# A change to a kernel

A Trainium2 kernel in raw Bass. Each change is traced through the code before it is run; then its result is given, and at the end why.

## The inputs

From the reference program:

~~~python
kernel_name = 'mk_gps_d2_gnn_r16_e6b60b'
~~~

The reference program's inputs, by name, type and shape:

~~~text
x: float32 [6250, 256]
src: int32 [100000]
dst: int32 [100000]
edge_attr_10: float32 [100000, 10]
edge_attr_4: float32 [100000, 4]
L0_gnn_W1: float32 [256, 1024]
L0_gnn_b1: float32 [1024]
L0_gnn_gamma: float32 [1024]
L0_gnn_beta: float32 [1024]
L0_gnn_W2: float32 [1024, 256]
L0_gnn_b2: float32 [256]
L0_mix_w_norm1: float32 [256]
L0_mix_w_qkv: float32 [256, 768]
L0_mix_w_out: float32 [256, 256]
L0_mix_b_out: float32 [256]
L0_mix_w_norm2: float32 [256]
L0_ffn_router_w1: float32 [256, 128]
L0_ffn_router_b1: float32 [128]
L0_ffn_router_w2: float32 [128, 6]
L0_ffn_router_b2: float32 [6]
L0_ffn_expert_w1: float32 [6, 256, 256]
L0_ffn_expert_b1: float32 [6, 256]
L0_ffn_expert_w2: float32 [6, 256, 256]
L0_ffn_expert_b2: float32 [6, 256]
L0_ffn_expert_w3: float32 [6, 256, 256]
L0_ffn_expert_b3: float32 [6, 256]
L1_gnn_w_00_0: float32 [64, 64]
L1_gnn_w_11_0: float32 [64, 64]
L1_gnn_w_01_1: float32 [64, 64]
L1_gnn_w_10_1: float32 [64, 64]
L1_gnn_fc_w1: float32 [10, 64]
L1_gnn_fc_w2: float32 [64, 1]
L1_mix_Wqkv: float32 [1536, 256]
L1_mix_Wout: float32 [256, 512]
L1_mix_bout: float32 [256]
L1_ffn_Wr: float32 [256, 8]
L1_ffn_br: float32 [8]
L1_ffn_W1: float32 [8, 256, 512]
L1_ffn_b1: float32 [8, 512]
L1_ffn_W2: float32 [8, 512, 256]
L1_ffn_b2: float32 [8, 256]
L1_ffn_gamma: float32 [256]
L1_ffn_beta: float32 [256]
~~~

## The kernel

This version passes the check below. Parts that the changes do not touch are left out, as marked.

~~~python
from contextlib import ExitStack
import concourse.bass as bass
from concourse import mybir
F32 = mybir.dt.float32
I32 = mybir.dt.int32
U32 = mybir.dt.uint32
ALU = mybir.AluOpType
ACT = mybir.ActivationFunctionType
AX = mybir.AxisListType.X
ds = bass.ds
N, D, E = 6250, 256, 100000
P = 128
TN = 125
# ... lines 14 to 18 left out
GE = 2 * TN
NG = E // GE
RR = 100
RU = E // RR
ST = RU // TN
# ... lines 24 to 27 left out
H1, HD1 = 8, 64
# ... lines 29 to 34 left out
    def done(self, ins, name):
        assert self.names[self.at % len(self.names)] == name, (self.names, self.at, name)
        self.at += 1
        ins.then_inc(self.sem, 1)
    def wait(self, eng, i, name):
        value = i * len(self.names) + self.names.index(name) + 1
        if not isinstance(value, int) or value > 0:
            eng.wait_ge(self.sem, value)
# ... lines 43 to 47 left out
    def wait(self, eng, u, h):
        value = 16 * self.per * (h + 1)
        if not isinstance(value, int) or value > 0:
            eng.wait_ge(self.sems[u], value)
def pipeline(eng, n, stages, unroll=2):
    deepest = max(lag for _, lag in stages)
    steps = n + deepest
    first = deepest + unroll
    def one(s, k=None):
        for fn, lag in stages:
            i = s - lag
            if k is not None:
                fn(k * unroll + i, i % unroll, k + i // unroll)
            elif 0 <= i < n:
                fn(i, i % unroll, i // unroll)
# ... lines 63 to 73 left out
def gps_kernel(nc, A, out):
# ... lines 75 to 90 left out
        def sb(self, name, shape, dt=F32):
            return self.ctx.enter_context(nc.sbuf_tensor(f"{self.name}_{name}", shape, dt))
# ... lines 93 to 95 left out
        def steps(self, name, *names):
            return Steps(self.sem(name), *names)
        def landing(self, name, slots, per=1):
            return Landing([self.sem(f"{name}{u}") for u in range(slots)], per)
    def sb(name, shape, dt=F32):
        return top.enter_context(nc.sbuf_tensor(name, shape, dt))
# ... lines 102 to 107 left out
    with top:
# ... lines 109 to 112 left out
        neg_half = sb("neg_half", [P, 16])
# ... lines 114 to 128 left out
        idx_d = scratch("idx_d", (P, RR * ST), I32)
# ... lines 130 to 132 left out
        base_d = scratch("base_d", (1, NG), I32)
        flag_d = scratch("flag_d", (1, 1), I32)
# ... lines 135 to 137 left out
        s_held = {engine: sem(f"held_{engine}") for engine in ("DVE", "PE", "Pool")}
        with nc.Block() as block:
            @block.gpsimd
            def _(e):
# ... lines 142 to 145 left out
                e.memset(neg_half[:, :], -0.5).then_inc(s_const, 1)
# ... lines 147 to 155 left out
        with Phase("p0") as ph:
            raw_i = ph.sb("raw_i", [RR, 2, RU], I32)
            raw_f = ph.sb("raw_f", [RR, 2, RU])
            idx = ph.sb("idx", [TN, RR, ST], I32)
            dst = ph.sb("dst", [TN, NG, 2])
            base = ph.sb("base", [TN, NG])
            base_i = ph.sb("base_i", [1, NG], I32)
            rel = ph.sb("rel", [TN, NG, 2])
            ok = ph.sb("ok", [TN, NG, 2])
            left = ph.sb("left", [TN, NG, 2])
            bad = ph.sb("bad", [TN, 1])
            flag = ph.sb("flag", [1, 1], I32)
            s_in, s_f, s_t, s_c, s_b, s_x, s_g, s_out = (ph.sem(n) for n in
                                                         ("in", "f", "t", "c", "b", "x", "g", "out"))
            with nc.Block() as block:
                @block.sync
                def _(e):
                    for k, name in enumerate(("src", "dst")):
                        e.dma_start(raw_i[:, k, :], A[name].rearrange("(r u) -> r u", u=RU)).then_inc(s_in, 16)
                    e.wait_ge(s_x, 1)
                    e.dma_start(idx_d[0:TN, :], idx[:, :, :].rearrange("p r s -> p (r s)")).then_inc(s_out, 16)
                    e.dma_start(rel_d[0:TN, :], rel[:, :, :].rearrange("p g j -> p (g j)")).then_inc(s_out, 16)
                    e.dma_start(left_d[0:TN, :], left[:, :, :].rearrange("p g j -> p (g j)")).then_inc(s_out, 16)
                    e.dma_start(base_d[:, :], base_i[:, :]).then_inc(s_out, 16)
                    e.dma_start(flag_d[:, :], flag[:, :]).then_inc(s_out, 16)
                    e.wait_ge(s_out, 5 * 16)
                @block.tensor
                def _(e):
                    e.wait_ge(s_f, 2)
                    for k in range(2):
                        for s in range(ST):
                            at = (s % 4) * RR
                            mm = e.transpose(ps[0:TN, 2 * k + s // 4, at:at + RR],
                                             raw_f[:, k, s * TN:(s + 1) * TN], ident[0:RR, 0:RR])
                    mm.then_inc(s_t, 1)
                    e.wait_ge(s_c, 4)
                    e.matmul(ps[0:TN, 4, 0:NG], ones[0:1, 0:TN], dst[0:1, :, 0],
                             start=True, stop=True).then_inc(s_b, 1)
                    e.wait_ge(s_g, 1)
                    e.matmul(ps[0:1, 5, 0:1], bad[:, :], ones[0:TN, 0:1], start=True, stop=True).then_inc(s_b, 1)
                @block.vector
                def _(e):
                    e.wait_ge(s_in, 32)
                    for k in range(2):
                        e.tensor_copy(raw_f[:, k, :], raw_i[:, k, :]).then_inc(s_f, 1)
                    e.wait_ge(s_t, 1)
                    for k, to in enumerate((idx[:, :, :], dst[:, :, :].rearrange("p (r q) j -> p r (q j)", r=RR))):
                        for b in range(2):
                            e.tensor_copy(to[:, :, 4 * b:4 * b + 4],
                                          ps[0:TN, 2 * k + b, 0:4 * RR].rearrange("p (s r) -> p r s", s=4))\
                             .then_inc(s_c, 1)
                    box = [0]
                    s_v = ph.sem("v")
                    def step(ins):
                        chained(e, ins, s_v, box)
                    e.wait_ge(s_b, 1)
                    step(e.tensor_scalar(base[:, :], ps[0:TN, 4, 0:NG], 0.0, float(N), ALU.max, ALU.min))
                    step(e.tensor_copy(base_i[:, :], base[0:1, :]))
                    e.wait_ge(s_c, 4)
                    wide = base[:, :].unsqueeze(2).broadcast_to([TN, NG, 2])
                    step(e.tensor_tensor(rel[:, :, :], dst[:, :, :], wide, ALU.subtract))
                    step(e.tensor_scalar(left[:, :, :], rel[:, :, :], 0.0, None, ALU.is_ge))
                    step(e.scalar_tensor_tensor(ok[:, :, :], rel[:, :, :], float(WIN), left[:, :, :],
                                                ALU.is_lt, ALU.mult))
                    step(e.scalar_tensor_tensor(rel[:, :, :], rel[:, :, :], 1.0, ok[:, :, :], ALU.add, ALU.mult))
                    step(e.tensor_scalar(rel[:, :, :], rel[:, :, :], -1.0, None, ALU.add))
                    step(e.tensor_scalar(ok[:, :, :], ok[:, :, :], -1.0, 1.0, ALU.mult, ALU.add))
                    e.tensor_reduce(bad[:, :], ok[:, :, :].rearrange("p g j -> p (g j)"), AX, ALU.add).then_inc(s_g, 1)
                    step(e.scalar_tensor_tensor(left[:, :, :], dst[:, :, :], 1.0, ok[:, :, :], ALU.add, ALU.mult))
                    step(e.tensor_scalar(left[:, :, :], left[:, :, :], -1.0, None, ALU.add))
                    e.wait_ge(s_b, 2)
                    step(e.tensor_copy(flag[:, :], ps[0:1, 5, 0:1]))
                    e.sem_inc(s_x, 1)
        class Rider:
            def __init__(self, period, end=None, **stages):
                self.period, self.end, self.stages = period, end, stages
            def on(self, e, engine, turn):
                def every(fn):
                    def stage(i, u, h):
                        if u % self.period == 0:
                            fn(e, h * (turn // self.period) + u // self.period, u // self.period, h)
                    return stage
                return [(every(fn), lag) for fn, lag in self.stages.get(engine, ())]
        def sum_edges(name, rows_d, weighted, add, riders=()):
            UG = 4
            TURN = 4 * UG if riders else 2 * UG
            def groups(e, engine, stages):
# ... lines 243 to 250 stand in the diff
            parts = 4 if weighted else 1
            with Phase(name) as ph:
                idx = ph.sb("idx", [TN, RR, ST], I32)
# ... lines 254 to 260 stand in the diff
                    wt = ph.sb("wt", [TN, NG, 2, 4])
                    hotw = ph.sb("hotw", [TN, HS, 2, 4, WIN])
                start = ph.sb("start", [TN, 1])
# ... lines 264 to 270 stand in the diff
                def make_hot(e, pair, u):
                    return e.tensor_tensor(hot[:, u, :, :],
                                           iota[0:TN, 0:width].unsqueeze(1).broadcast_to([TN, 2, width]),
                                           pair.unsqueeze(2).broadcast_to([TN, 2, width]), ALU.is_equal)
                def make_weighted(e, w_pair, u):
                    return [e.tensor_tensor(hotw[:, u, j, :, :],
                                            hot[:, u, j, :].unsqueeze(1).broadcast_to([TN, 4, WIN]),
                                            w_pair[:, j, :].unsqueeze(2).broadcast_to([TN, 4, WIN]), ALU.mult)
                            for j in range(2)]
                def sums(e, b, u, slot):
                    for c in range(DC):
                        for j in range(2):
                            lhs = got[:, slot + j, c * P:(c + 1) * P]
                            if weighted:
                                at, n = (0, 4 * WIN) if c == 0 else (4 * WIN, 3 * WIN)
                                rhs = hotw[:, u, j, :, :].rearrange("p k w -> p (k w)")[:, c * WIN:4 * WIN]
                            else:
                                at, n, rhs = c * P, P, hot[:, u, j, :]
                            mm = e.matmul(ps[:, b, at:at + n], lhs, rhs, start=(j == 0), stop=(j == 1))
                    return mm
                with nc.Block() as block:
                    @block.sync
                    def _(e):
                        loads = [(idx[:, :, :].rearrange("p r s -> p (r s)"), idx_d[0:TN, :]),
                                 (rel[:, :, :].rearrange("p g j -> p (g j)"), rel_d[0:TN, :]),
                                 (base[:, :], base_d), (flag[:, :], flag_d)]
                        if weighted:
                            loads.append((wt[:, :, :, :].rearrange("p g j k -> p (g j k)"), w_d[0:TN, :]))
                        for dst, src in loads:
                            e.dma_start(dst, src).then_inc(s_in, 16)
                        e.wait_ge(s_in, 16 * len(loads))
                        groups(e, "sync", [])
                        for rider in riders:
                            if rider.end:
                                rider.end(e)
                        if not weighted:
                            e.dma_start(w1[:, :, :], chunked(A["L0_gnn_W1"])).then_inc(s_w1, 16)
                    @block.scalar
                    def _(e):
                        groups(e, "scalar", [])
                    @block.gpsimd
                    def _(e):
# ... lines 313 to 329 stand in the diff
                        e.wait_ge(s_in, 16 * (4 + weighted))
                        def prepare(i, u, h):
                            summed.wait(e, i - HS, "sums")
                            ready.done(make_hot(e, rel[:, ds(i, 1), :].rearrange("p g j -> p (g j)"), u % HS), "hot")
                            if weighted:
                                ready.wait(e, i, "hot")
                                both = make_weighted(e, wt[:, ds(i, 1), :, :].rearrange("p g j k -> p (g j) k"), u % HS)
                                ready.done(both[1], "hotw")
                        def accumulate(i, u, h):
                            at = e.value_load(base[0:1, ds(i, 1)], min_val=0, max_val=N)
                            summed.wait(e, i, "sums")
                            added.wait(e, i - 1, "add")
                            added.done(add(e, at, u % BANKS), "add")
                        groups(e, "vector", [(prepare, 0), (accumulate, HS - 1)])
                    @block.tensor
                    def _(e):
                        def group(i, u, h):
                            slot = 2 * (u % UG)
                            landed.wait(e, slot, h)
                            landed.wait(e, slot + 1, h)
                            ready.wait(e, i, "hotw" if weighted else "hot")
                            added.wait(e, i - BANKS, "add")
                            summed.done(sums(e, u % BANKS, u % HS, slot), "sums")
                        groups(e, "tensor", [(group, 0)])
                NW = (N + WIN - 1) // WIN
                s_l, s_rows, s_hot, s_sum, s_add = (ph.sem(n) for n in ("l", "rows", "hot", "sum", "add"))
                s_idx, s_pe, s_dve, s_chain = (ph.sem(n) for n in ("idx", "go_pe", "go_dve", "chain"))
                with nc.Block() as block:
                    @block.sync
                    def _(e):
                        e.dma_start(rel[:, :, :].rearrange("p g j -> p (g j)"), left_d[0:TN, :]).then_inc(s_l, 16)
                        e.wait_ge(s_l, 16)
                    @block.gpsimd
                    def _(e):
                        some = e.value_load(flag[0:1, 0:1], min_val=0, max_val=E)
# ... lines 365 to 375 stand in the diff
                                    e.sem_clear(s)
                                e.sem_inc(s_pe, 1)
                                e.sem_inc(s_dve, 1)
                    @block.tensor
                    def _(e):
                        some = e.value_load(flag[0:1, 0:1], min_val=0, max_val=E)
                        with e.If(some > 0):
                            with e.Fori(0, NG) as g:
                                e.wait_ge(s_rows, g * 32 + 32)
                                e.sem_inc(s_held["PE"], 1)
                                with e.Fori(0, NW) as w:
                                    e.wait_ge(s_add, w + 1)
                                    e.wait_ge(s_hot, w + 1)
                                    sums(e, 0, 0, 0).then_inc(s_sum, 1)
                                e.wait_ge(s_pe, 1)
                                e.sem_clear(s_pe)
                    @block.vector
                    def _(e):
                        e.wait_ge(s_l, 16)
                        some = e.value_load(flag[0:1, 0:1], min_val=0, max_val=E)
                        links = 3 if weighted else 2
                        with e.If(some > 0):
                            with e.Fori(0, NG) as g:
                                e.memset(start[:, :], -float(WIN)).then_inc(s_chain, 1)
                                with e.Fori(0, NW) as w:
                                    e.wait_ge(s_chain, w * links + 1)
                                    e.tensor_scalar(start[:, :], start[:, :], float(WIN), None, ALU.add)\
                                     .then_inc(s_chain, 1)
                                    e.wait_ge(s_chain, w * links + 2)
                                    e.tensor_scalar(off[:, :], rel[:, ds(g, 1), :].rearrange("p g j -> p (g j)"),
                                                    start[:, 0:1], None, ALU.subtract).then_inc(s_chain, 1)
                                    e.wait_ge(s_chain, w * links + 3)
                                    ins = make_hot(e, off[:, :], 0)
                                    if weighted:
                                        ins.then_inc(s_chain, 1)
                                        e.wait_ge(s_chain, w * links + 4)
                                        ins = make_weighted(
                                            e, wt[:, ds(g, 1), :, :].rearrange("p g j k -> p (g j) k"), 0)[1]
                                    ins.then_inc(s_hot, 1)
                                    e.wait_ge(s_sum, w + 1)
                                    add(e, w * WIN, 0).then_inc(s_add, 1)
                                e.wait_ge(s_dve, 1)
                                e.sem_clear(s_dve)
        with Phase("p1") as ph:
            qT = ph.sb("qT", [P, DC, N])
            kv_acc = ph.sb("kv_acc", [P, DC * P + DC * HD0])
            inner = Phase("p1a")
            xin = inner.sb("xin", [TN, 2, 2, D])
            st = inner.sb("st", [TN, 2, 2, 6])
            mv = inner.sb("mv", [TN, 2, 2, 2])
            pre = inner.sb("pre", [TN, 2, 2, 2])
            rs = inner.sb("rs", [TN, 2, 2, 2])
            xn = inner.sb("xn", [TN, 2, 2, D])
            xr = inner.sb("xr", [TN, 2, 2, D])
            xrT = inner.sb("xrT", [P, 2, DC, BN])
            wqkv = inner.sb("wqkv", [P, DC, 3 * D])
            wn1 = inner.sb("wn1", [P, DC])
            ek = inner.sb("ek", [TN, 2, D])
            rk = inner.sb("rk", [TN, 2, D])
            k1 = inner.sb("k1", [TN, 2, 2, D])
            v1 = inner.sb("v1", [TN, 2, 2, D])
            eq = inner.sb("eq", [P, DC, BN])
            rq = inner.sb("rq", [P, DC, BN])
            s_w = inner.sem("w")
            s_ws = inner.sem("ws")
            x_in = inner.landing("x", 2)
            xn_out = inner.landing("xn", 2)
            stats = inner.steps("stats", "stats0", "stats1", "aggr0", "aggr1", "pre0", "pre1")
            root = inner.steps("root", "root")
            norm = inner.steps("norm", "xn0", "xn1", "xr0", "xr1")
            turn = inner.steps("turn", "xnT", "xrT")
            copied = inner.steps("copied", "cols", "xrT")
            proj = inner.steps("proj", "k", "q")
            acts = inner.steps("acts", "ek", "rk", "v", "eq", "rq")
            feat = inner.steps("feat", "k", "q")
            kvs = inner.steps("kvs", "kv")
            accd = inner.steps("accd", "acc")
            s_z = inner.sem("z")
            with nc.Block() as block:
                @block.sync
# ... lines 456 to 469 left out
                def _(e):
                    def roots(i, u, h):
                        stats.wait(e, i, "pre1")
                        norm.wait(e, i - 2, "xr1")
                        root.done(e.tensor_tensor(rs[:, u, :, :], pre[:, u, :, :],
                                                  neg_half[0:TN, 0:4].rearrange("p (a b) -> p a b", a=2),
                                                  ALU.pow), "root")
                    pipeline(e, NB, [(roots, 0)])
                @block.vector
                def _(e):
# ... lines 480 to 484 left out
                    def stage_stats(i, u, h):
# ... lines 486 to 493 left out
                        root.wait(e, i - 2, "root")
# ... lines 495 to 498 left out
                    def stage_norm(i, u, h):
                        root.wait(e, i, "root")
                        turn.wait(e, i - 2, "xrT")
                        xn_out.wait(e, u, h - 1)
                        for k, dst in enumerate((xn, xr)):
                            for t in range(2):
                                norm.done(e.tensor_scalar(dst[:, u, t, :], xin[:, u, t, :],
                                                          mv[:, u, t, 0:1], rs[:, u, t, k:k + 1],
# ... lines 507 to 662 left out
            def attention():
# ... lines 664 to 666 left out
                zs = inner.steps("zs", "eps", "inv", "qz")
# ... lines 668 to 671 left out
                roots2 = inner.steps("roots", "root")
# ... lines 673 to 691 left out
                def divide(e, i, u, h):
# ... lines 693 to 697 left out
                    zs.done(e.reciprocal(den[:, u, :, :], den[:, u, :, :]), "inv")
                    zs.wait(e, i, "inv")
# ... lines 700 to 712 left out
                def square(e, i, u, h):
# ... lines 714 to 720 left out
                def root(e, i, u, h):
                    msq.wait(e, i, "ms")
                    roots2.done(e.tensor_tensor(rr[:, u:u + 1], ss[:, u:u + 1], neg_half[0:TN, 0:1], ALU.pow), "root")
                def finish(e, i, u, h):
# ... lines 725 to 728 left out
                    roots2.wait(e, i, "root")
                    fin.done(e.scalar_tensor_tensor(hh[:, u, :], hw[:, u, :], rr[:, u:u + 1], hh[:, u, :],
                                                    ALU.mult, ALU.add), "y")
                return dict(sync=[(load, 4), (store, 17)], tensor=[(denominators, 2), (product, 6)],
                            vector=[(divide, 5), (add_xn, 8), (mean_square, 10), (finish, 16)],
                            scalar=[(square, 8)], gpsimd=[(root, 15)]), stored
            def radial_network():
# ... lines 736 to 753 left out
                def hidden(e, i, u, h):
                    copied.wait(e, i, "embT")
                    act.wait(e, i - 1, "silu")
                    for k in range(2):
                        half = slice(k * UU // 2, (k + 1) * UU // 2)
                        mm = e.matmul(ps[0:RR, 4 + k, 0:UU * C1 // 2], embT[:, u % 2, :],
                                      w1b[:, half, :].rearrange("p u c -> p (u c)"), start=True, stop=True)
# ... lines 761 to 774 left out
            def rider(period, parts):
                stages, end = parts
                return Rider(period, end, **stages)
# ... lines 778 to 781 left out
            sum_edges("p3", xn_d, False, add_columns,
                      riders=[rider(NG // NU, radial_network()), rider(NG // (2 * NB), attention())])
# ... lines 784 to 819 left out
        with Phase("p4") as ph:
# ... lines 821 to 830 left out
            with nc.Block() as block:
# ... lines 832 to 893 left out
                def _(e):
                    e.wait_ge(s_p, 1)
                    e.tensor_tensor(tmp[:, 1, :], tmp[:, 0, :], neg_half[:, 0:HC], ALU.pow).then_inc(s_p, 1)
# ... lines 897 to 908 left out
        class RowNorm:
            def __init__(self, ph, name, writes, tiles=2):
# ... lines 911 to 914 left out
                self.rs = ph.sb(f"{name}_rs", [TN, 2, tiles])
                self.stats = ph.steps(f"{name}_stats", *(f"stats{t}" for t in range(tiles)), *(f"aggr{t}" for t in range(tiles)),
                                      "pre")
                self.root = ph.steps(f"{name}_root", "root")
# ... lines 919 to 931 left out
            def roots(self, e, i, u):
                self.stats.wait(e, i, "pre")
                self.root.done(e.tensor_tensor(self.rs[:, u, :], self.pre[:, u, :], neg_half[0:TN, 0:self.tiles],
                                               ALU.pow), "root")
            def scaled(self, e, u, t, dst, src):
                return e.tensor_scalar(dst, src, self.mv[:, u, t, 0:1], self.rs[:, u, t:t + 1],
# ... lines 938 to 955 left out
        with Phase("p5") as ph:
# ... lines 957 to 979 left out
            with nc.Block() as block:
# ... lines 981 to 1058 left out
                def _(e):
                    pipeline(e, NB, [(lambda i, u, h: ln.roots(e, i, u), 0)])
                @block.vector
                def _(e):
# ... lines 1063 to 1076 left out
                    def f1_of(i, u, h):
                        ln.root.wait(e, i, "root")
# ... lines 1079 to 1088 left out
        with Phase("p5r") as ph:
# ... lines 1090 to 1101 left out
            with nc.Block() as block:
                @block.vector
                def _(e):
# ... lines 1105 to 1115 left out
                    step(e.reciprocal(big[:, :], big[:, :]))
# ... lines 1117 to 1123 left out
                    step(e.reciprocal(gate[:, :, 0], big[:, :]))
# ... lines 1125 to 1134 left out
        with Phase("p6") as ph:
# ... lines 1136 to 1157 left out
            with nc.Block() as block:
# ... lines 1159 to 1175 left out
                def at_block(when, fn):
                    def stage(m, u, h):
                        if u % NE == when:
                            fn(h * 2 + u // NE, u // NE, h)
                    return stage
                def experts(e, stages):
                    pipeline(e, NB * NE, stages, unroll=2 * NE)
# ... lines 1183 to 1260 left out
                def _(e):
                    pipeline(e, NB, [(lambda i, u, h: ln.roots(e, i, u), 0)])
                @block.vector
                def _(e):
                    def current(i, u, h):
                        mixed.wait(e, i * NE - NE - 1, "t1")
                        wturn.wait(e, i - 2, "t")
                        cur.done(e.tensor_copy(wcur[:, u, :, :], routes[:, ds(i * 2, 2), :]), "w")
                    def begin(i, u, h):
                        bias3.wait(e, i, "b3")
                        x_in.wait(e, u, h)
                        x_out.wait(e, u, h - 1)
                        init.done(e.tensor_tensor(acc[:, u, :, :], ps[0:TN, 7, :].rearrange("p (t f) -> p t f", t=2),
                                                  x1[:, u, :, :], ALU.add), "x1")
                    def weigh(m, u, h):
                        b = u // NE
                        if u % NE == 0:
                            init.wait(e, h * 2 + b, "x1")
                        else:
                            mixed.wait(e, m - 1, "t1")
                        up[2].wait(e, m, "mm")
                        for t in range(2):
                            mixed.done(e.scalar_tensor_tensor(acc[:, b, t, :], ps[0:TN, 4 + u % 2, t * D:(t + 1) * D],
                                                              wcur[:, b, t, u % NE:u % NE + 1], acc[:, b, t, :],
                                                              ALU.mult, ALU.add), f"t{t}")
                    def row_stats(i, u, h):
                        mixed.wait(e, i * NE + NE - 1, "t1")
                        ln.row_stats(e, i, u, acc[:, u, :, :])
                    def normed(i, u, h):
                        ln.root.wait(e, i, "root")
                        turn.wait(e, i - 2, "turn")
                        m_out.wait(e, u, h - 1)
                        for t in range(2):
                            ln.norm.done(ln.scaled(e, u, t, xm[:, u, t, 0:MUL], acc[:, u, t, 0:MUL]), f"s{t}")
                            ln.norm.done(ln.scaled(e, u, t, xm[:, u, t, MUL:D].rearrange("p (m i) -> p i m", m=3),
                                                   acc[:, u, t, MUL:D].rearrange("p (i m) -> p i m", m=3)), f"v{t}")
                    experts(e, [(at_block(NE - 1, normed), 5), (weigh, LC), (at_block(NE - 1, row_stats), LC),
                                (at_block(0, begin), 2), (at_block(0, current), 0)])
        p6w.__exit__(None)
        layer0.close()
        SL = 6
        layer1 = ExitStack()
        msg = layer1.enter_context(nc.sbuf_tensor("msg", [P, SL, NPAD], F32))
        INNER = H1 * HD1
        IC = INNER // P
        acc = layer1.enter_context(nc.sbuf_tensor("acc", [P, IC, P], F32))
        p7 = Phase("p7")
        wkv = p7.sb("wkv", [P, DC, 2 * INNER])
        means = p7.sb("means", [P, DC * 2 * H1])
        xmT = p7.sb("xmT", [P, DC, TN])
        sq = p7.sb("sq", [TN, 2 * H1, HD1])
        v1 = p7.sb("v1", [TN, INNER])
        k1 = p7.sb("k1", [TN, INNER])
        ms = p7.sb("ms", [TN, 2, 2 * H1])
        pr = p7.sb("pr", [TN, 2, H1])
        rs = p7.sb("rs", [TN, 2, H1])
        s_w, s_p, s_mz = (p7.sem(n) for n in ("w", "p", "msg_zero"))
        with nc.Block() as block:
            @block.sync
            def _(e):
                e.dma_start(wkv[:, :, :], chunked(A["L1_mix_WkvT"])).then_inc(s_w, 16)
                e.wait_ge(s_w, 16)
            @block.vector
            def _(e):
                e.memset(msg[:, 0:1, :], 0.0).then_inc(s_mz, 1)
                e.memset(acc[:, :, :], 0.0).then_inc(s_p, 1)
                e.wait_ge(s_w, 16)
                heads = wkv[:, :, :].rearrange("p c (h d) -> p (c h) d", d=HD1)
                e.tensor_reduce(means[:, :], heads, AX, ALU.add).then_inc(s_p, 1)
                e.wait_ge(s_p, 2)
                e.scalar_tensor_tensor(heads, means[:, :].unsqueeze(2).broadcast_to([P, DC * 2 * H1, HD1]),
                                       -1.0 / HD1, heads, ALU.mult, ALU.add).then_inc(s_p, 1)
            @block.gpsimd
            def _(e):
                e.memset(msg[:, 1:3, :], 0.0).then_inc(s_mz, 1)
                e.wait_ge(s_mz, 2 + SL - 3)
                e.wait_ge(s_p, 3)
            @block.scalar
            def _(e):
                for k in range(3, SL):
                    e.activation(msg[:, k, :], iota[:, 0:1].broadcast_to([P, NPAD]), ACT.Copy).then_inc(s_mz, 1)
        def kv_products():
            K, V, DOTS = (4, 7), 5, 6
            x_in = p7.landing("x", 1)
            proj = p7.steps("proj", "k", "v")
# ... lines 1346 to 1351 stand in the diff
            def load(e, i, u, h):
                proj.wait(e, i - 1, "v")
                x_in.start(e.dma_start(xmT[:, :, :],
                                       xmT_d[ds(h, 1), :, :].rearrange("b p (c t n) -> (b p) c t n", c=DC, t=2)
                                       [:, :, u, :]), 0)
            def project(e, i, u, h):
                x_in.wait(e, 0, i)
                for bank, name, at in ((K[u], "k", 0), (V, "v", INNER)):
                    if name == "k":
                        kn.wait(e, i - 2, "k")
                    else:
                        squares.wait(e, i - 1, "copy")
                    for c in range(DC):
                        mm = e.matmul(ps[0:TN, bank, :], xmT[:, c, :], wkv[:, c, at:at + INNER],
                                      start=(c == 0), stop=(c == DC - 1))
                    proj.done(mm, name)
            def square(e, i, u, h):
                sizes.wait(e, i - 1, "sum")
                dots.wait(e, i - 1, "dots")
                for q, bank, name in ((0, K[u], "k"), (H1, V, "v")):
                    proj.wait(e, i, name)
                    squares.done(e.activation(sq[:, q:q + H1, :].rearrange("p h d -> p (h d)"), ps[0:TN, bank, :],
                                              ACT.Square), name)
                squares.done(e.activation(v1[:, :], ps[0:TN, V, :], ACT.Copy), "copy")
            def size(e, i, u, h):
                squares.wait(e, i, "v")
                root.wait(e, i - 2, "root")
                sizes.done(e.tensor_reduce(ms[:, u, :], sq[:, :, :], AX, ALU.add), "sum")
                sizes.wait(e, i, "sum")
                sizes.done(e.tensor_scalar(ms[:, u, :], ms[:, u, :], 1.0 / HD1, 1e-5, ALU.mult, ALU.add), "mean")
                sizes.wait(e, i, "mean")
                sizes.done(e.tensor_tensor(pr[:, u, :], ms[:, u, 0:H1], ms[:, u, H1:2 * H1], ALU.mult), "prod")
# ... lines 1384 to 1392 stand in the diff
                                        ps[0:TN, K[u], :].rearrange("p (h d) -> p h d", h=H1),
                                        rs[:, u, :].unsqueeze(2).broadcast_to([TN, H1, HD1]), ALU.mult), "k")
            def products(e, i, u, h):
                kn.wait(e, i, "k")
                squares.wait(e, i, "copy")
                accd.wait(e, i - 1, "acc")
                for j in range(IC):
                    js = slice(j * P, (j + 1) * P)
                    mm = e.matmul(ps[:, DOTS, js], v1[:, js], k1[:, js], start=True, stop=True)
                dots.done(mm, "dots")
            def accumulate(e, i, u, h):
                dots.wait(e, i, "dots")
                accd.wait(e, i - 1, "acc")
# ... lines 1406 to 1412 stand in the diff
                return e.tensor_tensor(to, to, source, ALU.add)
            sums = ps[:, bank, 0:7 * WIN].rearrange("p (k n) -> p k n", k=7)
            add(msg[:, 0:5, ds(at, WIN)], sums[:, 0:5, :])
            add(msg[0:MUL, 5:6, ds(at, WIN)], sums[0:MUL, 5:6, :])
            return add(msg[MUL:P, 5:6, ds(at, WIN)], sums[MUL:P, 6:7, :])
        sum_edges("p8", xm_d, True, add_messages, riders=[kv_products()])
        p7.__exit__(None)
        p7f = Phase("p7f")
        mix1 = p7f.sb("mix1", [P, DC, D])
        wq = p7f.sb("wq", [P, IC, D])
        wo = p7f.sb("wo", [P, IC, D])
        a1 = p7f.sb("a1", [P, IC, D])
        same = p7f.sb("same", [P, P])
        s_w, s_z, s_f, s_m = (p7f.sem(n) for n in ("w", "z", "f", "m"))
        with nc.Block() as block:
            @block.sync
            def _(e):
                e.dma_start(wq[:, :, :], chunked(A["L1_mix_Wq"])).then_inc(s_w, 16)
                e.dma_start(wo[:, :, :], chunked(A["L1_mix_WoutT"])).then_inc(s_w, 16)
                e.wait_ge(s_w, 32)
            @block.gpsimd
            def _(e):
                e.memset(same[:, :], 0.0).then_inc(s_z, 1)
                e.wait_ge(s_z, 1)
                for q in range(2):
                    qs = slice(q * HD1, (q + 1) * HD1)
                    e.memset(same[qs, qs], 1.0 / N).then_inc(s_z, 1)
            @block.tensor
            def _(e):
                e.wait_ge(s_w, 32)
                e.wait_ge(s_f, 1)
                for j in range(IC):
                    mm = e.matmul(ps[:, 6 + j // 2, (j % 2) * D:(j % 2 + 1) * D], acc[:, j, :], wo[:, j, :],
                                  start=True, stop=True)
                mm.then_inc(s_m, 1)
                e.wait_ge(s_f, 2)
                for c in range(DC):
                    for j in range(IC):
                        mm = e.matmul(ps[:, 0, c * D:(c + 1) * D], wq[:, j, c * P:(c + 1) * P], a1[:, j, :],
                                      start=(j == 0), stop=(j == IC - 1))
                mm.then_inc(s_m, 1)
            @block.vector
            def _(e):
                e.wait_ge(s_z, 3)
                e.tensor_tensor(acc[:, :, :], acc[:, :, :], same[:, :].unsqueeze(1).broadcast_to([P, IC, P]),
                                ALU.mult).then_inc(s_f, 1)
                e.wait_ge(s_m, 1)
                e.tensor_copy(a1[:, :, :], ps[:, 6:8, :].rearrange("p b (k n) -> p (b k) n", k=2)).then_inc(s_f, 1)
                e.wait_ge(s_m, 2)
                e.tensor_copy(mix1[:, :, :], ps[:, 0, :].rearrange("p (c n) -> p c n", c=DC)).then_inc(s_f, 1)
                e.wait_ge(s_f, 3)
        with Phase("p9") as ph:
            wm = ph.sb("wm", [P, SL, D])
            parts = ph.sb("parts", [P, 4, MUL])
            bout = ph.sb("bout", [TN, D])
            mt = ph.sb("mt", [P, 2, SL, TN])
            xmT = ph.sb("xmT", [P, 2, DC, TN])
            x2 = ph.sb("x2", [TN, 2, D])
            xb = ph.sb("xb", [TN, 2, D])
            x3 = ph.sb("x3", [TN, 2, D])
            f3 = ph.sb("f3", [TN, 2, D])
            f3T = ph.sb("f3T", [P, 2, DC, TN])
            fsum = ph.sb("fsum", [P, DC, 2 * NB])
            s_w, s_z, s_p, s_o = (ph.sem(n) for n in ("w", "z", "p", "o"))
            x_in = ph.landing("xi", 2, 2)
            x_out, f_out, t_out = (ph.landing(n, 2) for n in ("xo", "fo", "to"))
            fixed = ph.steps("fixed", "msg")
            rows = ph.steps("rows", "rows")
            sums3 = ph.steps("sums", "xb", "x3")
            ln = RowNorm(ph, "ln", ("f",), tiles=1)
            turn = ph.steps("turn", "turn")
            copied = ph.steps("copied", "c0", "c1")
            ALPHA = (2.0 * MUL) ** -0.5 / 4.0
            LO, HI = slice(0, MUL), slice(MUL, 2 * MUL)
            W00, W11, W01, W10 = range(4)
            MAPS = [(0, LO, W01, 1.0, 1), (0, HI, W11, 3.0 ** -0.5, 0),
                    (1, LO, W00, 1.0, 0), (1, HI, W10, 1.0, 1),
                    (2, LO, W01, 1.0, 2), (3, LO, W01, 1.0, 3),
                    (4, LO, W10, 1.0, 2), (4, HI, W10, 1.0, 3),
                    (5, LO, W11, 3.0 ** -0.5, 0), (5, HI, W11, 3.0 ** -0.5, 0)]
            def tile_of(dram, i):
                return dram[ds(i * TN, TN), :]
            with nc.Block() as block:
                @block.sync
                def _(e):
                    for k, name in enumerate(("00_0", "11_0", "01_1", "10_1")):
                        for half in (LO, HI):
                            e.dma_start(parts[half, k, :], A[f"L1_gnn_w_{name}"]).then_inc(s_w, 16)
# ... lines 1501 to 1523 left out
                def _(e):
                    e.memset(wm[:, :, :], 0.0).then_inc(s_z, 1)
                    e.wait_ge(s_z, 1)
                    pipeline(e, 2 * NB, [(lambda i, u, h: ln.roots(e, i, u), 0)])
# ... lines 1528 to 1561 left out
                def _(e):
                    e.wait_ge(s_z, 1)
                    e.wait_ge(s_w, 9 * 16)
                    for slot, half, k, factor, m in MAPS:
                        to = wm[half, slot, 0:MUL] if m == 0 else wm[half, slot, MUL + m - 1:D:3]
                        e.tensor_scalar(to, parts[half, k, :], ALPHA * factor, None, ALU.mult).then_inc(s_p, 1)
# ... lines 1568 to 1576 left out
                    def f3_of(i, u, h):
                        ln.root.wait(e, i, "root")
# ... lines 1579 to 1584 left out
        with Phase("p11") as ph:
# ... lines 1586 to 1608 left out
            chosen = router.sb("chosen", [1, 2], I32)
# ... lines 1610 to 1612 left out
            with nc.Block() as block:
# ... lines 1614 to 1655 left out
                def _(e):
# ... lines 1657 to 1659 left out
                    def softmax(k):
# ... lines 1661 to 1665 left out
                        step(e.reciprocal(one[:, :], one[:, :]))
# ... lines 1667 to 1676 left out
                    step(e.reciprocal(lg[:, :], lg[:, :]))
# ... lines 1678 to 1688 left out
                    step(e.reciprocal(gate[:, 0:1], one[:, :]))
# ... lines 1690 to 1716 left out
            with nc.Block() as block:
# ... lines 1718 to 1769 left out
                def _(e):
                    pipeline(e, NB, [(lambda i, u, h: ln.roots(e, i, u), 0)])
                @block.vector
                def _(e):
# ... lines 1774 to 1785 left out
                    def finish(i, u, h):
                        x_in.wait(e, u, h)
                        y_out.wait(e, u, h - 1)
                        ln.root.wait(e, i, "root")
# ... lines 1790 to 1821 left out
~~~

## The check

Each version is built for the chip and then run in the instruction-level simulator with its race detector on. The run must end, and the outputs must be finite and agree with the reference within bounds. A version can fail by a data race, a semaphore race, a deadlock, NaN or inf, wrong values, a read of memory that it has not written, or a refusal by the build. The simulator fills memory that was never written with NaN and refuses most reads of bytes that still belong to an earlier tile. The race detector takes semaphore waits and drains, with what follows from them, as order. Queue order serves between TensorE's matmuls and transposes, except in the row-tile case below; on another engine it does not order a compute instruction's write after an earlier compute instruction's read, whatever the distance. It also counts as data races, when nothing orders them, two engines on one PSUM bank and 32-partition quadrant, reads included; two matmuls from different row tiles of one tiling mode into one bank and quadrant; and two Pool instructions in which different Q7 cores both read or both write the same 16 partitions, the cores being counted from each operand's start partition. A wait on an engine's compute instruction covers its earlier compute instructions. Most reads of SBUF or PSUM bytes last written under another tensor's name are refused, padding included.

## Change 1, to the kernel above

~~~diff
--- before.py
+++ after.py
@@ -243,8 +243,16 @@
                 own = [(lambda i, u, h, fn=fn: fn(i, u % (2 * UG), h * (TURN // UG) + u // UG), lag)
                        for fn, lag in stages]
                 beside = [stage for rider in riders for stage in rider.on(e, engine, TURN)]
-                if own or beside:
+                if engine == "gpsimd":
+                    unrolled(own + beside)
+                elif own or beside:
                     pipeline(e, NG, own + beside, unroll=TURN)
+            def unrolled(stages):
+                for s in range(NG + max(lag for _, lag in stages)):
+                    for fn, lag in stages:
+                        i = s - lag
+                        if 0 <= i < NG:
+                            fn(i, i % TURN, i // TURN)
             HS = 4
             BANKS = 4
             width = WIN if weighted else P
@@ -254,7 +262,7 @@
                 rel = ph.sb("rel", [TN, NG, 2])
                 base = ph.sb("base", [1, NG], I32)
                 flag = ph.sb("flag", [1, 1], I32)
-                now = ph.sb("now", [TN, 2, 2 * UG], I32)
+                now = ph.sb("now", [TN, 2], I32)
                 got = ph.sb("got", [TN, 2 * UG, D])
                 hot = ph.sb("hot", [TN, HS, 2, width])
                 if weighted:
@@ -264,7 +272,6 @@
                 off = ph.sb("off", [TN, 2])
                 s_in, s_z = ph.sem("in"), ph.sem("z")
                 landed = ph.landing("got", 2 * UG)
-                put = ph.steps("put", "idx")
                 ready = ph.steps("ready", *(("hot", "hotw") if weighted else ("hot",)))
                 summed = ph.steps("summed", "sums")
                 added = ph.steps("added", "add")
@@ -313,17 +320,13 @@
                         e.wait_ge(s_in, 16 * (4 + weighted))
                         def gather(i, u, h):
                             summed.wait(e, i - UG, "sums")
-                            half = u // UG
-                            if u % UG == 0:
-                                flat = idx[:, :, :].rearrange("p r s -> p (r s)")
-                                put.done(e.tensor_copy(now[:, half, :], flat[:, ds(h * 2 * UG, 2 * UG)]), "idx")
-                                put.wait(e, h, "idx")
                             e.sem_inc(s_held["Pool"], 1)
+                            edge_cols = idx[:, :, :].rearrange("p r s -> p (r s)")
                             for j in range(2):
-                                slot = 2 * (u % UG) + j
+                                slot, g = 2 * (i % UG) + j, 2 * i + j
                                 landed.start(e.indirect_dma_start(
                                     got[:, slot, :], None, rows_d,
-                                    bass.IndirectOffsetOnAxis(ap=now[:, half, slot:slot + 1], axis=0)), slot)
+                                    bass.IndirectOffsetOnAxis(ap=edge_cols[:, g:g + 1], axis=0)), slot)
                         groups(e, "gpsimd", [(gather, 0)])
                     @block.vector
                     def _(e):
@@ -365,11 +368,11 @@
                         with e.If(some > 0):
                             with e.Fori(0, NG) as g:
                                 flat = idx[:, :, :].rearrange("p r s -> p (r s)")
-                                e.tensor_copy(now[:, 0, 0:2], flat[:, ds(g * 2, 2)]).then_inc(s_idx, 1)
+                                e.tensor_copy(now[:, :], flat[:, ds(g * 2, 2)]).then_inc(s_idx, 1)
                                 e.wait_ge(s_idx, 1)
                                 for j in range(2):
                                     e.indirect_dma_start(got[:, j, :], None, rows_d, bass.IndirectOffsetOnAxis(
-                                        ap=now[:, 0, j:j + 1], axis=0)).then_inc(s_rows, 16)
+                                        ap=now[:, j:j + 1], axis=0)).then_inc(s_rows, 16)
                                 e.sem_inc(s_add, 1)
                                 e.wait_ge(s_add, NW + 1)
                                 for s in (s_idx, s_hot, s_sum, s_add, s_chain):
@@ -1346,6 +1349,7 @@
             squares = p7.steps("sq", "k", "v", "copy")
             sizes = p7.steps("sizes", "sum", "mean", "prod")
             root = p7.steps("root", "root")
+            inverse = p7.steps("inverse", "inv")
             kn = p7.steps("kn", "k")
             dots = p7.steps("dots", "dots")
             accd = p7.steps("accd", "acc")
@@ -1384,9 +1388,11 @@
             def roots(e, i, u, h):
                 sizes.wait(e, i, "prod")
                 kn.wait(e, i - 2, "k")
-                root.done(e.tensor_tensor(rs[:, u, :], pr[:, u, :], neg_half[0:TN, 0:H1], ALU.pow), "root")
+                root.done(e.activation(rs[:, u, :], pr[:, u, :], ACT.Sqrt), "root")
             def scale_k(e, i, u, h):
                 root.wait(e, i, "root")
+                inverse.done(e.reciprocal(rs[:, u, :], rs[:, u, :]), "inv")
+                inverse.wait(e, i, "inv")
                 squares.wait(e, i, "k")
                 dots.wait(e, i - 1, "dots")
                 kn.done(e.tensor_tensor(k1[:, :].rearrange("p (h d) -> p h d", h=H1),
@@ -1406,7 +1412,7 @@
                 flat = acc[:, :, :].rearrange("p j d -> p (j d)")
                 accd.done(e.tensor_tensor(flat, flat, ps[:, DOTS, :], ALU.add), "acc")
             return Rider(NG // (2 * NB), None, sync=[(load, 0)], tensor=[(project, 5), (products, 13)],
-                         scalar=[(square, 5)], gpsimd=[(roots, 14)],
+                         scalar=[(square, 5), (roots, 10)],
                          vector=[(size, 9), (scale_k, 15), (accumulate, 16)])
         def add_messages(e, at, bank):
             def add(to, source):
~~~

### Trace

1. Hunks in order.
- `groups`: for "gpsimd", the stages go through a new Python loop `unrolled` instead of `pipeline`.
- `now` shrinks from [TN, 2, 8] to [TN, 2].
- The steps object `put` and its semaphore go.
- `gather`: the Pool copy into `now` and `put.wait` go. The DMA offsets come from `idx` columns `g = 2 * i + j`, and `got` slots from `i % UG`.
- Fallback loop: it uses `now[:, :]` and `now[:, j:j + 1]`.
- `kv_products`: a new steps object `inverse` is added.
- `roots`: Pool pow becomes ScalarE Sqrt on `pr`, `rs`. `scale_k` adds a Vector reciprocal on `rs` in place and a wait.
- Rider: `roots` moves from gpsimd lag 14 to scalar lag 10.

2. Does `unrolled` hand each stage the arguments that `pipeline` did? NG = 100000 / 250 = 400 and TURN = 16. `pipeline` gives `(k * unroll + i, i % unroll, k + i // unroll)`, and `unrolled` gives `(i, i % TURN, i // TURN)`.
- Group i = 0 gets u 0, h 0. Group i = 21 gets u 5, h 1, and i = 399 gets u 15, h 24.
- The `own` wrapper turns these into u % 8 and `h * 4 + u // 4`. For i = 21 that is 4 + 1 = 5 = 21 // 4, and for i = 399 it is 96 + 3 = 99.

The stage order inside a step is `own + beside`, as in the call to `pipeline`. The name `unrolled` is bound in `sum_edges` before any block calls `groups`. The arguments agree.

3. Riders on Pool in p3: attention has `gpsimd=[(root, 15)]` with period 400 / 50 = 8. The loop runs s from 0 to at least 414. At s = 15 the stage index is 0, so root 0 has u 0. At s = 23 the index is 8, giving root 1 with u 1. At s = 407 the index is 392: u = 8, h = 24, so root is 24 * 2 + 1 = 49, the last. That makes fifty calls, one `roots2.done` each. Whether `radial_network` has a Pool stage is in left-out lines; it would receive the same numbers, as plain integers. `Steps.wait` takes integers and skips values at or below 0.

4. Are the gather columns the same edges? The removed copy took columns 8h to 8h + 7, and group i read slot 2 * (i % 4) + j of it. For i = 21, h = 5, j = 1 that was column 40 + 3 = 43, and the new g is 42 + 1 = 43. The last is 2 * 399 + 1 = 799. `idx` is [125, 100, 8], so its flat row has RR * ST = 800 columns, and 799 is inside. Slots 2 * (i % 4) + j match the Tensor block's `slot = 2 * (u % UG)`, because 16 and 8 are multiples of 4.

5. Who writes `idx` before the first gather reads it? The sync block loads it with `then_inc(s_in, 16)`. Pool's stages follow `e.wait_ge(s_in, 16 * (4 + weighted))`, which is the full count: 4 loads unweighted, 5 weighted. The Trainium skill's DMA page says only the full increment shows that all data landed, and this wait needs all of it. Nothing writes `idx` later in the phase, so the lost `put.wait` guarded only the copy into `now`. The operand is int32, [125, 1], dim 0 stepping one row: the same form as the old offset, with a longer row.

6. Can a gather overwrite `got` too soon? Group 4 writes slots 0 and 1 after `summed.wait(e, 0, "sums")`, value 1, which is Tensor's completion for group 0. Group 21 waits for 18, which is group 17 done, with the same slots 2 and 3. Group 399 waits for 396. The landing semaphore of slot 2 gets 16 from group 21 only after group 17's 16 was waited on by Tensor, so no two in-flight DMAs share one slot's count. `landed.start` is in left-out lines and unchanged.

7. Does the fallback still order `now`? The copy writes [125, 2] from two columns, and `e.wait_ge(s_idx, 1)` precedes both DMAs. The next trip's copy comes after `e.wait_ge(s_add, NW + 1)`, which needs the sums, which need `s_rows` at g * 32 + 32. The first block no longer reads or writes `now`, so its first writer is this copy. No printed line still names `put`, or indexes `now` with three dimensions.

8. Sqrt on ScalarE: `pr` and `rs` slices are fp32 [125, 8] in SBUF, which is legal. `pr` is the product of two means with 1e-5 added to each, so at least 1e-10: no negative root, no division by zero. 1 / sqrt(pr) equals pr to the power -0.5. The ScalarE page measures sqrt at up to 58 ULP over [1,2), about 7e-6 relative, and advises exactly Sqrt plus the Vector reciprocal rather than Rsqrt. It also says the back end puts a table load before activations that need one, so Square and Copy beside Sqrt do not change the values.

9. Hazards on `pr` and `rs`.
- `pr[u]` is rewritten in `size` after `root.wait(e, i - 2, "root")`, now ScalarE's completion of the Sqrt that read it.
- Sqrt i reads after `sizes.wait(e, i, "prod")`.
- Sqrt i writes `rs[u]` after `kn.wait(e, i - 2, "k")`. That completion also covers the earlier reciprocal i - 2 on Vector.
- The reciprocal follows `root.wait(e, i, "root")`, and the multiply follows `inverse.wait(e, i, "inv")`, value i + 1.

A same-engine read after write would be unsafe without that last wait. The semaphore is incremented by Vector alone, once per i, up to 50.

10. Could the move deadlock ScalarE's single queue? With period 8, square(i) sits at step 8i + 5 and roots(i) at 8i + 10, so the order is square 0, roots 0, square 1, roots 1. Square 1 (step 13) waits for dots 0. Dots 0 is Tensor step 13, waiting for kn 0, Vector step 15, waiting for root 0, ScalarE step 10. That one is ahead of square 1 in the queue, so no cycle there.

Roots 0 needs `prod` 0 from Vector step 9, which needs square 0's "v", already earlier. Can Vector reach step 15 while Tensor sits at 13? At step 15 it prepares group 15, waiting for sums of 11, and accumulates group 12. Tensor's list starts with `group`, so sums 13 are issued before products. Its gathers need only sums 9, and Pool no longer waits on anything of the rider. Vector proceeds and scale_k 0 runs. A middle trip, i = 20, shifts all by 160. At the end, roots 49 is step 402 and scale_k 49 is step 407; ScalarE's pipeline runs to 400 + 10 steps, so it is reached. The prologue and tail lines of `pipeline` are partly left out; the lag 10 lies below lags 13 and 16 that it serves elsewhere.

11. PSUM and resources: Sqrt and reciprocal touch only SBUF, so no bank meets a new engine. In p8 `put` leaves and `inverse` arrives, so the semaphore count is level; p3 has one fewer. SBUF use does not grow. The names "inverse" and "root" are separate Steps objects.

12. Weighing: no place leads to a fault. The riskiest new access is the in-place reciprocal on `rs` between ScalarE's write and Vector's multiply; `root.wait(e, i, "root")` and `inverse.wait(e, i, "inv")` close it, and `kn.wait(e, i - 2, "k")` closes reuse. The direct read of `idx` is closed by the `s_in` wait. Some risk stays in unseen lines of `pipeline` and of the radial rider. The forecast is that the version passes.

Verdict before the run: it passes the check (chance of passing: 88 in 100).

### Result

The version passed the check. It also gave the right result on a Trainium2 chip.

## Why change 1 passed

A near version deadlocked:

~~~text
DeadlockException: Deadlock detected!
simulate(): machine quiescent with 6 timeline(s) still parked — deadlock:
  Core 0: ACT waits for PE, PE waits for DVE, DVE waits for ACT.
  The program has branches, so an instruction said to be still to come may never run.
  Core 0: ACT is stuck at I-10642 (EventSemaphore, just before kernel.py:1377): p7_dots (Sem116) is 0 and must be >= 1. PE I-16296 (Matmult, kernel.py:1407) would add 1, but comes 4 instructions after I-16292, where PE is stuck; 5 more instructions would add to it.
[cut]
~~~

From that version to this one:

~~~diff
--- before.py
+++ after.py
@@ -1413,5 +1413,5 @@
                 accd.done(e.tensor_tensor(flat, flat, ps[:, DOTS, :], ALU.add), "acc")
             return Rider(NG // (2 * NB), None, sync=[(load, 0)], tensor=[(project, 5), (products, 13)],
-                         scalar=[(square, 5), (roots, 14)],
+                         scalar=[(square, 5), (roots, 10)],
                          vector=[(size, 9), (scale_k, 15), (accumulate, 16)])
         def add_messages(e, at, bank):
~~~

The riskiest place is the rider's move of `roots` from the Pool queue to ScalarE, where it shares one in-order queue with `square`. The code gives a cycle if `square` 1 is issued before `roots` 0:
- `square` 1 holds `dots.wait(e, i - 1, "dots")`, so it needs dots 0.
- `products` 0 holds `kn.wait(e, i, "k")`.
- `scale_k` 0 holds `root.wait(e, i, "root")`, which `roots` 0 increments.

The rider's period is 8, so `square` runs at steps 8i + 5 and comes to i = 1 at step 13. With `(roots, 10)`, `roots` 0 is at step 10, ahead of it.

In the near version `(roots, 14)` put `roots` 0 at step 14, behind `square` 1. Its message shows ACT stuck with p7_dots at 0 where it must be >= 1, and PE I-16296, which would add 1, coming 4 instructions after the stuck I-16292. It states the ring: ACT waits for PE, PE for DVE, DVE for ACT. The printed part, which is cut, does not name the semaphores of PE and DVE; they are likely `kn` and `root`.

Before the change `roots` sat on Pool with lag 14, a separate queue that a blocked `square` could not hold back. The ScalarE strict FIFO is the skill's statement; the lags come from the code.

The trace in hindsight. Step 10 decided it: it placed `square` at 8i + 5 and `roots` at 8i + 10, walked the waits through dots 0, kn 0 and root 0, and found step 10 ahead of step 13. Recounted, those numbers hold, as do `roots` 49 at step 402, within ScalarE's 410 steps, and `scale_k` 49 at step 407, within Vector's 416.

One remark in step 8 is inexact: for `Rsqrt` the ScalarE page names the Vector reciprocal followed by a Sqrt, and the change does the Sqrt first, so it is not exactly the advised order.

Steps 3, 6 and 10 touched left-out lines: the radial rider, `landed.start` and the tail of `pipeline`. The pass settles that they hold in the simulator. The separate chip run gave the right result, so the accuracy of Sqrt with the reciprocal was sufficient there.

To carry over. When a pipeline stage moves onto an engine that already runs another stage of the same chain, compute each stage's step from period and lag, and check that the moved producer is issued before any instruction on that in-order queue whose wait depends on it.
